# A change to a kernel

A Trainium2 kernel in raw Bass. Each change is traced through the code before it is run; then its result is given, and at the end why.

## The inputs

The reference program's inputs, by name, type and shape:

~~~text
L0_attn_x: float32 [2, 1024, 256]
L0_attn_W_in: float32 [1344, 256]
L0_attn_conv_w: float32 [768, 4]
L0_attn_dt_bias: float32 [64]
L0_attn_A_log: float32 [64]
L0_attn_D: float32 [64]
L0_attn_norm_w: float32 [512]
L0_attn_W_out: float32 [256, 512]
L0_ffn_w_gate: float32 [256, 8]
L0_ffn_w_gate_up: float32 [8, 256, 256]
L0_ffn_w_down: float32 [8, 128, 256]
L0_ffn_w_sh_gate_up: float32 [256, 1024]
L0_ffn_w_sh_down: float32 [512, 256]
L1_attn_w_qkv: float32 [768, 256]
L1_attn_b_qkv: float32 [768]
L1_attn_w_out: float32 [256, 256]
L1_attn_b_out: float32 [256]
L1_ffn_w1: float32 [1024, 256]
L1_ffn_b1: float32 [1024]
L1_ffn_w2: float32 [256, 1024]
L1_ffn_b2: float32 [256]
L2_attn_ln_scale: float32 [256]
L2_attn_ln_bias: float32 [256]
L2_attn_mix_k: float32 [256]
L2_attn_mix_v: float32 [256]
L2_attn_mix_r: float32 [256]
L2_attn_time_first: float32 [256]
L2_attn_time_decay: float32 [256]
L2_attn_Wk: float32 [256, 256]
L2_attn_Wv: float32 [256, 256]
L2_attn_Wr: float32 [256, 256]
L2_attn_Wo: float32 [256, 256]
L2_ffn_wq_gate: int32 [704, 256]
L2_ffn_s_gate: float32 [704]
L2_ffn_wq_up: int32 [704, 256]
L2_ffn_s_up: float32 [704]
L2_ffn_wq_down: int32 [256, 704]
L2_ffn_s_down: float32 [256]
L3_attn_ln1_g: float32 [256]
L3_attn_ln1_b: float32 [256]
L3_attn_ln2_g: float32 [256]
L3_attn_ln2_b: float32 [256]
L3_attn_tm_g: float32 [256]
L3_attn_tm_b: float32 [256]
L3_attn_time_decay: float32 [256]
L3_attn_time_first: float32 [256]
L3_attn_Wk: float32 [256, 256]
L3_attn_Wv: float32 [256, 256]
L3_attn_Wr: float32 [256, 256]
L3_attn_Wo: float32 [256, 256]
L3_attn_bo: float32 [256]
L3_attn_cm_g: float32 [256]
L3_attn_cm_b: float32 [256]
L3_attn_Wck: float32 [256, 1024]
L3_attn_Wcv: float32 [1024, 256]
L3_attn_Wcr: float32 [256, 256]
L3_ffn_router_weight: float32 [8, 256]
L3_ffn_router_bias: float32 [8]
L3_ffn_gate_up_proj: float32 [8, 256, 512]
L3_ffn_gate_up_proj_bias: float32 [8, 512]
L3_ffn_down_proj: float32 [8, 256, 256]
L3_ffn_down_proj_bias: float32 [8, 256]
~~~

## The kernel

This version passes the check below. Parts that the changes do not touch are left out, as marked.

~~~python
from contextlib import ExitStack
import concourse.bass as bass
from concourse import mybir
from concourse.alu_op_type import AluOpType as ALU
F32 = mybir.dt.float32
BF16 = mybir.dt.bfloat16
I32 = mybir.dt.int32
U32 = mybir.dt.uint32
ACT = mybir.ActivationFunctionType
AX = mybir.AxisListType
P = 128
BATCH, SEQ, DIM = 2, 1024, 256
TOKENS = BATCH * SEQ
TILES = TOKENS // P
GROUP = 512
GT = GROUP // P
HALVES = SEQ // GROUP
DK = DIM // P
HID, HEADS, HEAD_P, STATE, CONV_K = 512, 64, 8, 128, 4
# ... lines 20 to 47 left out
class Event:
    def __init__(self, sem, per, credit=0, base=0):
        self.sem, self.per, self.credit, self.base = sem, per, credit, base
    def grant(self, eng):
        eng.sem_inc(self.sem, self.credit)
    def done(self, trip, n=None):
        n = self.per - 1 if n is None else n
        return self.base + self.credit + trip * self.per + n + 1
    def room(self, trip, n=0):
        return self.base + trip * self.per + n + 1
# ... lines 58 to 61 left out
    def wait_room(self, pe, trip, n):
        pe.wait_ge(self.freed.sem, self.freed.room(trip, n))
    def wait_filled(self, eng, trip, n):
        eng.wait_ge(self.filled.sem, self.filled.done(trip, n))
# ... lines 66 to 70 left out
def layer0(nc, mem, ctx, io):
    sb, ps, sem = mem.scoped(ctx, "l0")
    BLK = 32
    NB = P // BLK
# ... lines 75 to 81 left out
    before = sb("before", [P, 1, P])
    after = sb("after", [P, P])
    lower = mem.lower
    exp_a = sb("exp_a", [P, HEADS])
    stats = sb("stats", [P, TILES, 6])
    moments = sb("moments", [P, TILES, 2])
    rstd = sb("rstd", [P, TILES])
    xa = mem.xa
# ... lines 90 to 102 left out
    rw = sb("rw", [P, 4, HID])
# ... lines 104 to 114 left out
    turn = sb("turn", [P, NB, BLK])
# ... lines 116 to 132 left out
    fill = flat[:, 0:P].rearrange("p (e t) -> p e t", e=N_EXP)
# ... lines 134 to 139 left out
    lg, rank, chosen, first = [t.rearrange("p (t e) -> p t e", e=N_EXP) for t in tables[0:4]]
    prior = tables[4]
# ... lines 142 to 193 left out
    jobs = Jobs(mem, banks, 1, order)
# ... lines 195 to 320 left out
        def mm(out, lhsT, rhs, start=True, stop=True, **kw):
            return nc.tensor.matmul(out, lhsT, rhs, start=start, stop=stop, **kw)
# ... lines 323 to 380 left out
                    last = nc.tensor.transpose(jobs.bank(("tx", f))[:, k * P:(k + 1) * P],
                                               xg[f % 3][:, k * P:(k + 1) * P], ident[:, :])
# ... lines 383 to 838 left out
    def _(dve):
# ... lines 840 to 844 left out
            jobs.free(nc.vector.tensor_tensor(xt, jobs.bank(("down", g, n)), xt, ALU.add), ("down", g, n))
# ... lines 846 to 855 left out
        def measure(n):
            for t in range(n * GT, (n + 1) * GT):
                nc.vector.bn_stats(stats[:, t, :], x[:, t, :])
            dve.drain()
            for t in range(n * GT, (n + 1) * GT):
                nc.vector.bn_aggr(moments[:, t, :], stats[:, t, :])
            dve.drain()
            tiles = slice(n * GT, (n + 1) * GT)
            nc.vector.tensor_scalar(moments[:, tiles, 1], moments[:, tiles, 1], 1e-5, None, ALU.add).then_inc(
                moments_ready.sem, 1)
# ... lines 866 to 1025 left out
        def next_state(g, c):
# ... lines 1027 to 1034 left out
            jobs.wait_filled(dve, 0, ("next", g, c))
            nc.vector.tensor_tensor(st[:, :], st[:, :], jobs.bank(("next", g, c)), ALU.add).then_inc(state_ready.sem, 1)
            jobs.free(dve.drain(), ("next", g, c))
# ... lines 1038 to 1055 left out
        def tile_step(f):
            if 0 <= f - 1 < MOE_TILES:
# ... lines 1058 to 1067 left out
                jobs.free(dve.drain(), ("gu", i))
# ... lines 1069 to 1075 left out
        def add(t):
            dve.wait_ge(moe.fetched[t], 16 * TOP_K)
            for i in range(TOP_K):
                dve.drain()
                last = nc.vector.scalar_tensor_tensor(out=x[:, t, :], in0=got[TOP_K * t + i],
                                                      scalar=share[:, i, t:t + 1], in1=x[:, t, :],
                                                      op0=ALU.mult, op1=ALU.add)
            last.then_inc(added.sem, 1)
# ... lines 1084 to 1119 left out
        normalise(0, xa).then_inc(xa_ready.sem, 1)
# ... lines 1121 to 1125 left out
        for n in range(1, GROUPS):
            normalise(n, xa[:, n * GT:(n + 1) * GT, :]).then_inc(xa_ready.sem, 1)
# ... lines 1128 to 1246 left out
    def bank(self, job):
        return self.banks[:, self.place[job][0], :]
    def wait_room(self, pe, trip, job):
        b, n = self.place[job]
        pe.wait_ge(self.freed[b].sem, self.freed[b].room(trip, n))
    def fill(self, last, job):
        last.then_inc(self.filled[self.place[job][0]].sem, 1)
    def wait_filled(self, eng, trip, job):
        b, n = self.place[job]
        eng.wait_ge(self.filled[b].sem, self.filled[b].done(trip, n))
    def free(self, last, job):
        last.then_inc(self.freed[self.place[job][0]].sem, 1)
HB_TILES = SEQ // P
FFN_BLK = 8
BIT_EPS = 1e-8
def layer1(nc, mem, ctx, io):
    sb, ps, sem = mem.scoped(ctx, "l1")
    x, ident, ones, col, row, w = mem.x, mem.ident, mem.ones, mem.col, mem.row, mem.l1
    stats = sb("stats", [P, TILES, 6])
    moments = sb("moments", [P, TILES, 2])
    rstd = sb("rstd", [P, TILES])
# ... lines 1268 to 1299 left out
    jobs = Jobs(mem, banks, BATCH, order)
# ... lines 1301 to 1319 left out
        def mm(out, lhsT, rhs, start=True, stop=True):
            return nc.tensor.matmul(out, lhsT, rhs, start=start, stop=stop)
# ... lines 1322 to 1395 left out
    def _(act):
        with act.Fori(0, BATCH) as b:
            for hf in range(HALVES):
# ... lines 1399 to 1402 left out
                for m in range(DK):
                    jobs.wait_filled(act, b, ("q", hf, m))
                    nc.scalar.activation(qT[:, m, half], jobs.bank(("q", hf, m)), ACT.Identity,
                                         bias=q_bias[:, m:m + 1]).then_inc(q_ready.sem, 1)
                    jobs.free(act.drain(), ("q", hf, m))
                for f in range(FFN_BLK):
                    jobs.wait_filled(act, b, ("f", hf, f))
                    nc.scalar.activation(hT[:, f, :], jobs.bank(("f", hf, f)), ACT.Gelu,
                                         bias=col("b1", f)).then_inc(h_ready.sem, 1)
                    jobs.free(act.drain(), ("f", hf, f))
            def turn(qt):
# ... lines 1414 to 1435 left out
    def _(pool):
        for n in range(1, TILES // GT):
            pool.wait_ge(moments_ready.sem, moments_ready.done(0, n))
            tiles = slice(n * GT, (n + 1) * GT)
            nc.gpsimd.tensor_tensor(rstd[:, tiles], moments[:, tiles, 1], mem.neg_half[:, tiles], ALU.pow).then_inc(
# ... lines 1441 to 1463 left out
    def _(dve):
        jobs.grant(dve)
        def statistics(n):
# ... lines 1467 to 1472 left out
            tiles = slice(n * GT, (n + 1) * GT)
            nc.vector.tensor_scalar(moments[:, tiles, 1], moments[:, tiles, 1], 1e-5, None, ALU.add).then_inc(
# ... lines 1475 to 1485 left out
        for b in range(BATCH):
            for hf in range(HALVES):
# ... lines 1488 to 1504 left out
                for t in range(GT // 2):
                    jobs.wait_filled(dve, b, ("d", hf, t))
                    xt = x[:, bass.ds(t0 + 2 * t, 2), :]
# ... lines 1508 to 1510 left out
            def turn(qt):
# ... lines 1512 to 1518 left out
            def project(qt):
# ... lines 1520 to 1523 left out
                xt = x[:, b * HB_TILES + qt, :]
# ... lines 1525 to 1546 left out
def layer2(nc, mem, ctx, io):
    sb, ps, sem = mem.scoped(ctx, "l2")
    x, ident, ones, col, row, w = mem.x, mem.ident, mem.ones, mem.col, mem.row, mem.l2
    groups = BATCH * HALVES
    stats = sb("stats", [P, TILES, 6])
    moments = sb("moments", [P, TILES, 2])
    rstd = sb("rstd", [P, TILES])
    above = sb("above", [P, TILES])
# ... lines 1555 to 1563 left out
    kk = sb("kk", [P, DK, GROUP])
    vv = sb("vv", [P, DK, GROUP])
    rr = sb("rr", [P, DK, GROUP])
# ... lines 1567 to 1569 left out
    e1 = sb("e1", [P, DK, GROUP])
    e2 = sb("e2", [P, DK, GROUP])
    c1, c2, c2v = mixed[:, 0, :, :], mixed[:, 1, :, :], mixed[:, 2, :, :]
    rw = e1
# ... lines 1574 to 1577 left out
    for g in range(groups):
# ... lines 1579 to 1582 left out
            names += [("o", g - 1, t) for t in range(GT // 2)]
        names += [("g", g, 3), ("u", g, 3)]
# ... lines 1585 to 1592 stand in the diff
    xn_ready = Event(sem("l2_xn_ready"), 1)
    x2_ready = Event(sem("l2_x2_ready"), 1)
# ... lines 1595 to 1597 left out
    mix_ready = Event(sem("l2_mix_ready"), 3)
    kvr_ready = Event(sem("l2_kvr_ready"), 6)
# ... lines 1600 to 1605 stand in the diff
    block = ctx.enter_context(nc.Block())
    @block.sync
# ... lines 1608 to 1611 left out
    def _(pe):
        def mm(out, lhsT, rhs, start=True, stop=True):
            return nc.tensor.matmul(out, lhsT, rhs, start=start, stop=stop)
        def turn(g, name, src):
# ... lines 1616 to 1637 left out
        def down(g):
            pe.wait_ge(h_ready.sem, h_ready.done(g))
            for t in range(GT // 2):
                jobs.wait_room(pe, 0, ("down", g, t))
# ... lines 1642 to 1648 left out
        def output(g):
            pe.wait_ge(rw_ready.sem, rw_ready.done(g))
            for t in range(GT // 2):
                jobs.wait_room(pe, 0, ("o", g, t))
                for i in range(2):
                    out = jobs.bank(("o", g, t))[:, i * DIM:(i + 1) * DIM]
                    tok = slice((2 * t + i) * P, (2 * t + i + 1) * P)
                    for k in range(DK):
                        last = mm(out, rw[:, k, tok], w.o[:, k, :], k == 0, k == DK - 1)
                jobs.fill(last, ("o", g, t))
        pe.wait_ge(w.sem, 16 * 8)
        for g in range(groups):
# ... lines 1661 to 1667 left out
            turn(g, "x2T", x2)
            hidden(g, 2)
            if g > 0:
                output(g - 1)
            hidden(g, 3)
            time_mix(g, 0, "k", w.k)
            time_mix(g, 1, "v", w.v)
            time_mix(g, 2, "r", w.r)
# ... lines 1676 to 1682 stand in the diff
            rows = q_rows(u)
            jobs.wait_filled(act, 0, ("g", g, u))
            act.wait_ge(h_ready.sem, h_ready.room(g, u))
            nc.scalar.activation(sg[0:rows, u % 2, :], jobs.bank(("g", g, u))[0:rows, :], ACT.Silu,
                                 scale=col("s_gate", u)[0:rows, :]).then_inc(silu_ready.sem, 1)
# ... lines 1688 to 1698 left out
        for g in range(groups):
# ... lines 1700 to 1705 left out
            nc.scalar.activation(x2T[:, 1, 1:], jobs.bank(("x2T", g, 1)), ACT.Identity, bias=col("ln_bias", 1),
                                 scale=col("ln_scale", 1)).then_inc(xT_act.sem, 1)
# ... lines 1708 to 1717 left out
            for n in range(DK):
                jobs.wait_filled(act, 0, ("r", g, n))
                nc.scalar.activation(rr[:, n, :], jobs.bank(("r", g, n)), ACT.Sigmoid).then_inc(kvr_ready.sem, 1)
# ... lines 1721 to 1723 left out
            for n, buf in enumerate((c1, c2, e2, e1)):
                act.wait_ge(arg_ready.sem, arg_ready.done(g, n))
# ... lines 1726 to 1731 stand in the diff
            pool.wait_ge(moments_ready.sem, moments_ready.done(0, n))
            tiles = slice(n * GT, (n + 1) * GT)
            nc.gpsimd.tensor_tensor(rstd[:, tiles], above[:, tiles], mem.neg_half[:, tiles], ALU.pow).then_inc(
                rstd_ready.sem, 1)
            pool.drain()
            nc.gpsimd.tensor_tensor(rstd2[:, tiles], moments[:, tiles, 1], rstd[:, tiles], ALU.mult)
            pool.drain()
            nc.gpsimd.tensor_tensor(rstd2[:, tiles], rstd2[:, tiles], rstd[:, tiles], ALU.mult)
            pool.drain()
            nc.gpsimd.tensor_scalar(rstd2[:, tiles], rstd2[:, tiles], 1e-5, None, ALU.add)
            pool.drain()
            nc.gpsimd.tensor_tensor(rstd2[:, tiles], rstd2[:, tiles], mem.neg_half[:, tiles], ALU.pow).then_inc(
                rstd2_ready.sem, 1)
        def skip(g):
# ... lines 1746 to 1751 stand in the diff
        skip(1)
# ... lines 1753 to 1759 stand in the diff
            for t in range(n * GT, (n + 1) * GT):
                nc.vector.bn_stats(stats[:, t, :], x[:, t, :])
            dve.drain()
            for t in range(n * GT, (n + 1) * GT):
                nc.vector.bn_aggr(moments[:, t, :], stats[:, t, :])
            dve.drain()
# ... lines 1766 to 1771 stand in the diff
                dve.wait_ge(skip_added.sem, skip_added.done(g - 1))
            for t in range(GT):
                at = g * GT + t
                last = nc.vector.tensor_scalar(xn[:, t, :], x[:, at, :], moments[:, at, 0:1], rstd[:, at:at + 1],
# ... lines 1776 to 1795 left out
        def add(name, g):
            if name == "down":
                dve.wait_ge(skip_added.sem, skip_added.done(g))
            for t in range(GT // 2):
                jobs.wait_filled(dve, 0, (name, g, t))
                xt = x[:, g * GT + 2 * t:g * GT + 2 * t + 2, :]
                last = nc.vector.tensor_tensor(xt, xt, jobs.bank((name, g, t)).rearrange(
                    "p (t d) -> p t d", t=2), ALU.add)
                jobs.free(last, (name, g, t))
            dve.drain()
        def mix(g, i, name):
# ... lines 1807 to 1819 left out
        def exponents(g):
# ... lines 1821 to 1830 left out
            nc.vector.tensor_tensor(c2[:, :, :], kk[:, :, :], pmax[:, :, 1:], ALU.subtract).then_inc(
# ... lines 1832 to 1840 left out
            nc.vector.tensor_tensor(e1[:, :, :], pmax[:, :, 0:GROUP], q[:, :, :], ALU.subtract).then_inc(
# ... lines 1842 to 1869 left out
        def invert(k):
            nc.vector.reciprocal(kk[:, k, :], kk[:, k, :])
        def gated(g):
            nc.vector.tensor_tensor(e1[:, :, :], e1[:, :, :], rr[:, :, :], ALU.mult)
            dve.drain()
            nc.vector.tensor_tensor(rw[:, :, :], e1[:, :, :], kk[:, :, :], ALU.mult).then_inc(rw_ready.sem, 1)
# ... lines 1876 to 1888 left out
        for g in range(groups):
# ... lines 1890 to 1897 left out
            if g > 0:
                gated(g - 1)
            take_x2T(g)
            mix(g, 0, "mix_k")
            hidden(g, 2)
            mix(g, 1, "mix_v")
            mix(g, 2, "mix_r")
            carry(g, x2T, 0.0)
# ... lines 1906 to 1911 stand in the diff
                norm(g + 1)
# ... lines 1913 to 1916 left out
                statistics(3)
# ... lines 1918 to 1929 stand in the diff
I_BLK = 2
CM_BLK = 8
GROUPS = TOKENS // GROUP
TOP_K = 2
MOE_TILES = (TOP_K * TOKENS - N_EXP) // P + N_EXP
def moe_slot(i):
    steps = []
    if i < MOE_TILES:
        steps.append(("gu", i))
# ... lines 1939 to 1949 left out
def layer3(nc, mem, ctx, io, out):
    sb, ps, sem = mem.scoped(ctx, "l3")
    x, ident, ones, col, row, w = mem.x, mem.ident, mem.ones, mem.col, mem.row, mem.l3
    stats = sb("stats", [P, GT, 6])
    moments = sb("moments", [P, GT, 2])
    rstd = sb("rstd", [P, GT])
    xn = mem.xa
    tmp = sb("tmp", [P, GT, DIM])
# ... lines 1958 to 1963 left out
    x2 = sb("x2", [P, GT, DIM])
# ... lines 1965 to 1974 stand in the diff
    rows_T = [xnT, mixT]
# ... lines 1976 to 1982 left out
    rank = sb("rank", [P, TILES, N_EXP])
# ... lines 1984 to 1986 left out
    prior = early[:, 0:P]
# ... lines 1988 to 2012 left out
    PAIRS = len(got) // TOP_K
# ... lines 2014 to 2028 stand in the diff
    for i in range(MOE_TILES + 2):
        PLAN += moe_slot(i) + beside.get(i, [])
    PLAN += [("fetch", t) for t in range(TILES)] + [("kc", 2)] + [("add", t) for t in range(2)]
    PLAN += [("vc", 2), ("turn_c", 3)] + [("add", t) for t in range(2, 6)] + [("kc", 3)]
    PLAN += [("add", t) for t in range(6, 12)] + [("vc", 3)] + [("add", t) for t in range(12, TILES)]
    names = []
    for step, n in PLAN:
        if step == "turn_x":
            names += [("xnT", n, k) for k in range(DK)]
        elif step == "route":
# ... lines 2039 to 2045 left out
        elif step in ("tx", "gu", "th", "dn"):
            names += [(step, n)]
        elif step == "time_row":
            names += [("time_row", n)]
        elif step == "turn":
            names += [("to", n, t) for t in range(GT // 2)]
        elif step == "turn_c":
            names += [("xc", n, k) for k in range(DK)]
        elif step == "kc":
            names += [("rc", n, t) for t in range(GT // 2)] + [("kc", n, f) for f in range(CM_BLK)]
# ... lines 2056 to 2062 stand in the diff
    rstd_ready = Event(mem.rstd_ready, len(norm_steps), base=3 * (TILES // GT))
    normed = [(step, n) for step, n in PLAN if step in ("nx", "nm", "nc")]
    normed_at = {step: i for i, step in enumerate(normed)}
    normed_ready = Event(sem("l3_normed_ready"), len(normed))
    turns = [(step, n) for step, n in PLAN if step in ("turn_x", "turn_l", "turn_c")]
# ... lines 2068 to 2074 left out
    rstd_l_ready = sem("l3_rstd_l_ready")
# ... lines 2076 to 2096 left out
    def _(sp):
# ... lines 2098 to 2110 left out
        for i in range(MOE_TILES + 2):
            if i + 3 < MOE_TILES:
                jobs.wait_filled(sp, 0, ("tx", i))
# ... lines 2114 to 2124 left out
    def _(pe):
        def mm(out, lhsT, rhs, start=True, stop=True):
            return nc.tensor.matmul(out, lhsT, rhs, start=start, stop=stop)
        def turn_all(name, g, src, t0):
            for k in range(DK):
                jobs.wait_room(pe, 0, (name, g, k))
                for t in range(GT):
                    last = nc.tensor.transpose(jobs.bank((name, g, k))[:, t * P:(t + 1) * P],
# ... lines 2133 to 2139 stand in the diff
            pe.wait_ge(turned_1.sem, turned_1.done(0, turned_at["turn_x", g]))
            jobs.wait_room(pe, 0, ("route", g))
            for t in range(GT):
                for k in range(DK):
                    last = mm(jobs.bank(("route", g))[:, N_EXP * t:N_EXP * (t + 1)], rows_T[g % 2][:, k, t * P:(t + 1) * P],
                              w.router[:, k, :], k == 0, k == DK - 1)
            jobs.fill(last, ("route", g))
        def dispatch(_):
# ... lines 2148 to 2153 left out
        def tx(i):
            pe.wait_ge(moe.xg_landed[i % 3], xg_base + 16 * (i // 3 + 1))
            jobs.wait_room(pe, 0, ("tx", i))
            for k in range(DK):
                last = nc.tensor.transpose(jobs.bank(("tx", i))[:, k * P:(k + 1) * P], xg[i % 3][:, k * P:(k + 1) * P],
                                           ident[:, :])
            jobs.fill(last, ("tx", i))
        expert = {}
        def gu(i):
# ... lines 2163 to 2166 left out
            jobs.wait_room(pe, 0, ("gu", i))
# ... lines 2168 to 2191 left out
        def turn_l(g):
            pe.wait_ge(normed_ready.sem, normed_ready.done(0, normed_at["nm", g]))
            turn_all("xl", g, tmp, 0)
        def mix(g):
            pe.wait_ge(turned_0.sem, turned_0.done(0, turned_at["turn_l", g]))
            pe.wait_ge(turned_1.sem, turned_1.done(0, turned_at["turn_l", g]))
# ... lines 2198 to 2206 left out
        def time_row(b):
            pe.wait_ge(vmix_ready.sem, vmix_ready.done(0, b))
            jobs.wait_room(pe, 0, ("time_row", b))
# ... lines 2210 to 2214 left out
        def turn(g):
# ... lines 2216 to 2225 left out
        def turn_c(g):
            pe.wait_ge(normed_ready.sem, normed_ready.done(0, normed_at["nc", g]))
            turn_all("xc", g, tmp, 0)
        def channel_in(g):
            pe.wait_ge(turned_0.sem, turned_0.done(0, turned_at["turn_c", g]))
            pe.wait_ge(turned_1.sem, turned_1.done(0, turned_at["turn_c", g]))
# ... lines 2232 to 2239 left out
            for f in range(CM_BLK):
                jobs.wait_room(pe, 0, ("kc", g, f))
# ... lines 2242 to 2245 left out
        def channel_out(g):
            pe.wait_ge(kc_ready.sem, kc_ready.done(0, (g + 1) * CM_BLK - 1))
            for t in range(GT // 2):
                jobs.wait_room(pe, 0, ("vc", g, t))
# ... lines 2250 to 2255 left out
        parts = {"turn_x": turn_x, "route": route, "dispatch": dispatch, "tx": tx, "gu": gu, "th": th, "dn": dn,
# ... lines 2257 to 2263 left out
    def _(act):
        def turn_x(g):
            if g > 1:
                jobs.wait_filled(act, 0, ("route", g - 2))
# ... lines 2268 to 2277 left out
        def weights(_):
            act.wait_ge(ranked.sem, 1)
            nc.scalar.activation(lg[:, :, :], lg[:, :, :], ACT.Exp).then_inc(dec_then_exp, 1)
        def turn_l(g):
            jobs.wait_filled(act, 0, ("xl", g, 1))
            act.wait_ge(mix_ready.sem, mix_ready.room(0, g))
            nc.scalar.activation(xlT[:, 1, 1:], jobs.bank(("xl", g, 1)), ACT.Identity, bias=col("tm_b", 1),
                                 scale=col("tm_g", 1)).then_inc(turned_1.sem, 1)
            jobs.free(act.drain(), ("xl", g, 1))
        def mix(g):
# ... lines 2288 to 2293 left out
        def tx(i):
            jobs.wait_filled(act, 0, ("tx", i))
            if i >= 2:
                jobs.wait_filled(act, 0, ("gu", i - 2))
            nc.scalar.activation(xgT[i % 2].rearrange("p k t -> p (k t)"), jobs.bank(("tx", i))[:, 0:DIM],
                                 ACT.Copy).then_inc(xgT_ready.sem, 1)
            jobs.free(act.drain(), ("tx", i))
        def sigmoid(i):
            act.wait_ge(g_ready.sem, g_ready.done(0, i))
            nc.scalar.activation(s_[:, :], g_[:, i % 2, :], ACT.Sigmoid, scale=ALPHA).then_inc(s_ready.sem, 1)
# ... lines 2304 to 2316 left out
        def scale(g):
# ... lines 2318 to 2321 left out
            for k in range(DK):
                last = nc.scalar.activation(toT[:, k, :], rT[:, k, hf * GROUP:(hf + 1) * GROUP], ACT.Copy,
                                            scale=ucol[:, k:k + 1])
            last.then_inc(to_ready.sem, 1)
            act.drain()
        def turn_c(g):
# ... lines 2328 to 2330 left out
            nc.scalar.activation(xcT[:, 1, 1:], jobs.bank(("xc", g, 1)), ACT.Identity, bias=col("cm_b", 1),
                                 scale=col("cm_g", 1)).then_inc(turned_1.sem, 1)
            jobs.free(act.drain(), ("xc", g, 1))
        def channel_in(g):
# ... lines 2335 to 2339 left out
            if g > 0:
                jobs.wait_filled(act, 0, ("vc", g - 1, GT // 2 - 1))
            for f in range(CM_BLK):
                jobs.wait_filled(act, 0, ("kc", g, f))
                nc.scalar.activation(kcT[:, f, :], jobs.bank(("kc", g, f)), ACT.Relu).then_inc(relu_ready.sem, 1)
                jobs.free(act.drain(), ("kc", g, f))
        parts = {"turn_x": turn_x, "dispatch": decays, "weights": weights, "turn_l": turn_l, "mix": mix,
# ... lines 2347 to 2351 left out
    def _(pool):
        def consts(_):
# ... lines 2354 to 2368 left out
        def power(step):
            def one(g):
                n = norm_at[step, g]
                pool.wait_ge(moments_ready.sem, moments_ready.done(0, n))
                nc.gpsimd.tensor_tensor(rstd[:, :], moments[:, :, 1], mem.neg_half[:, 0:GT], ALU.pow).then_inc(
                    rstd_ready.sem, 1)
            return one
        def power_x(g):
            tiles = slice(g * GT, (g + 1) * GT)
            pool.wait_ge(moments_ready.sem, moments_ready.done(0, norm_at["nx", g]))
# ... lines 2379 to 2392 stand in the diff
            for t in range(2 * g, 2 * g + 2):
                for i in range(TOP_K):
                    nc.gpsimd.indirect_dma_start(mem.slots_in, bass.IndirectOffsetOnAxis(slot_u[:, i, t:t + 1], 0),
                                                 xn[:, t, :], None).then_inc(moe.scattered, 16)
        def fetch(t):
# ... lines 2398 to 2402 left out
                pool.wait_ge(added.sem, added.done(0, t - PAIRS))
            for i in range(TOP_K):
# ... lines 2405 to 2411 stand in the diff
                parts[step](n)
    @block.vector
    def _(dve):
        def measure(src, eps):
            for t in range(GT):
                nc.vector.bn_stats(stats[:, t, :], src(t))
            dve.drain()
            for t in range(GT):
                nc.vector.bn_aggr(moments[:, t, :], stats[:, t, :])
            dve.drain()
            nc.vector.tensor_scalar(moments[:, :, 1], moments[:, :, 1], eps, None, ALU.add).then_inc(
                moments_ready.sem, 1)
# ... lines 2424 to 2438 left out
        def measure_x(g):
            tiles = range(g * GT, (g + 1) * GT)
# ... lines 2441 to 2448 left out
        def norm_x(g):
            dve.wait_ge(rstd_ready.sem, rstd_ready.done(0, norm_at["nx", g]))
# ... lines 2451 to 2453 left out
            last.then_inc(normed_ready.sem, 1)
        def route(g):
            jobs.wait_filled(dve, 0, ("route", g))
            last = nc.vector.tensor_tensor(lg[:, g * GT:(g + 1) * GT, :], jobs.bank(("route", g))[
                :, 0:GT * N_EXP].rearrange("p (t e) -> p t e", e=N_EXP), spread(row("router_bias"), 1, GT), ALU.add)
# ... lines 2459 to 2476 left out
        def dispatch(_):
# ... lines 2478 to 2524 left out
        def weights(_):
# ... lines 2526 to 2537 left out
        def bias(_):
# ... lines 2539 to 2546 left out
        def gu(i):
            bk = jobs.bank(("gu", i))
            jobs.wait_filled(dve, 0, ("gu", i))
# ... lines 2550 to 2553 left out
            jobs.free(dve.drain(), ("gu", i))
        def activate(i):
# ... lines 2556 to 2558 left out
            nc.vector.scalar_tensor_tensor(out=u_[:, i % 2, :], in0=u_[:, i % 2, :], scalar=1.0, in1=g_[:, i % 2, :],
# ... lines 2560 to 2566 stand in the diff
                                               op0=ALU.mult, op1=ALU.mult)
# ... lines 2568 to 2575 stand in the diff
            if g % HALVES == 0:
                nc.vector.memset(xlT[:, :, 0:1], 0.0)
# ... lines 2578 to 2580 left out
            dve.wait_ge(turned_1.sem, turned_1.done(0, turned_at["turn_l", g]))
# ... lines 2582 to 2589 left out
        def mix(g):
# ... lines 2591 to 2601 left out
        def time_row(b):
# ... lines 2603 to 2605 left out
            jobs.wait_filled(dve, 0, ("time_row", b))
            bo = COL_AT["bo"]
            nc.vector.tensor_tensor(ucol[:, :], jobs.bank(("time_row", b))[:, 0:DK], mem.cols[:, bo:bo + DK],
                                    ALU.add).then_inc(u_row_ready.sem, 1)
            jobs.free(dve.drain(), ("time_row", b))
        def turn(g):
# ... lines 2612 to 2619 left out
        def norm_o(g):
# ... lines 2621 to 2624 left out
        def norm_c(g):
            measure(lambda t: tmp[:, t, :], L3_EPS)
            normalise(norm_at["nc", g], lambda t: tmp[:, t, :], lambda t: tmp[:, t, :]).then_inc(normed_ready.sem, 1)
        def turn_c(g):
# ... lines 2629 to 2645 left out
        def channel_out(g):
            xg4 = x[:, g * GT:(g + 1) * GT, :]
            for t in range(GT // 2):
                jobs.wait_filled(dve, 0, ("vc", g, t))
                dve.wait_ge(rc_ready.sem, rc_ready.done(0, g * GT // 2 + t))
                rt = rc[:, 2 * t:2 * t + 2, :]
                last = nc.vector.tensor_tensor(rt, rt, jobs.bank(("vc", g, t)).rearrange("p (t d) -> p t d", t=2),
                                               ALU.mult)
# ... lines 2654 to 2657 left out
        def add(t):
            dve.wait_ge(moe.fetched[t % PAIRS], fetched_base + 16 * TOP_K * (t // PAIRS + 1))
            for i in range(TOP_K):
                last = nc.vector.scalar_tensor_tensor(out=x[:, t, :], in0=got[TOP_K * (t % PAIRS) + i],
                                                      scalar=share[:, i, t:t + 1], in1=x[:, t, :],
                                                      op0=ALU.mult, op1=ALU.add)
                if i + 1 < TOP_K:
# ... lines 2665 to 2671 stand in the diff
        tf = COL_AT["l3_time_first"]
        nc.vector.tensor_scalar(keep[:, :], mem.cols[:, tf:tf + DK], -1.0, 1.0, ALU.mult, ALU.add)
        dve.wait_ge(mem.row_ready, 16)
        for step, n in PLAN:
            if step in parts:
                parts[step](n)
class Named:
    pass
# ... lines 2680 to 2686 left out
class Memory(Named):
# ... lines 2688 to 2691 left out
        def sb(name, shape, dt=F32):
            return ctx.enter_context(nc.sbuf_tensor(f"{prefix}_{name}", shape, dt))
        def ps(name, shape, dt=F32):
            return ctx.enter_context(nc.psum_tensor(name, shape, dt))
        def sem(name):
            return self.ctx.enter_context(nc.semaphore(name))
        return sb, ps, sem
    def after_l0(self):
# ... lines 2700 to 2705 stand in the diff
        w.k, w.v, w.r, w.o = [take(DK, DIM) for _ in range(4)]
        w.gate, w.up = [take(DK, QH) for _ in range(2)]
        w.down = take(Q_BLK, DIM)
        w.sem = sem("w_l2")
        w = self.l3 = Named()
        w.sem, w.loads = sem("w_l3"), 9
        take = Taker(self.region_a)
        w.gate_up = take(N_EXP * DK, 2 * I_BLK * P)
        w.down = take(N_EXP * I_BLK, DIM)
# ... lines 2715 to 2720 left out
    def load_l2(self, sp, io):
# ... lines 2722 to 2726 left out
        down = w.down.bitcast(I32)
        sp.dma_start(down[:, 0:Q_BLK - 1, :], io["wq_downT"][0:full, :].rearrange("(k p) n -> p k n", p=P)).then_inc(
            w.sem, 16)
        sp.dma_start(down[0:QH - full, Q_BLK - 1, :], io["wq_downT"][full:QH, :]).then_inc(w.sem, 16)
# ... lines 2731 to 2750 left out
def start_up(mem):
    sb, _, sem = mem.scoped(mem.ctx, "all")
    mem.x = sb("x", [P, TILES, DIM])
    mem.ident = sb("ident", [P, P])
    mem.ones = sb("ones", [P, P])
    mem.neg_half = sb("neg_half", [P, TILES])
    mem.lower = sb("lower", [P, N_EXP, N_EXP])
    mem.cols = sb("cols", [P, N_COLS])
    mem.l0_rows = sb("l0_rows", [P, N_L0_ROWS])
    mem.x_ready, mem.col_ready = sem("x_ready"), sem("col_ready")
    mem.l0_row_ready, mem.row_ready = sem("l0_row_ready"), sem("row_ready")
    mem.moments_ready, mem.rstd_ready = sem("moments_ready"), sem("rstd_ready")
    mem.const_ready, mem.n_const = sem("const_ready"), 1
    mem.psum_filled = [sem(f"psum_filled{b}") for b in range(8)]
    mem.psum_freed = [sem(f"psum_freed{b}") for b in range(8)]
    mem.filled_base, mem.freed_base = [0] * 8, [0] * 8
# ... lines 2767 to 2773 left out
    mem.slots_in = mem.nc.dram_tensor("slots_in", (MOE_TILES * P, DIM), F32).ap()
    mem.slots_out = mem.nc.dram_tensor("slots_out", (MOE_TILES * P, DIM), F32).ap()
    mem.xa = sb("xa", [P, TILES, DIM])
    mem.region_a = sb("region_a", [P, 13088])
    mem.region_b = sb("region_b", [P, 6144])
# ... lines 2779 to 2783 left out
    w.down = take(L0_UNITS, DIM)
    w.out = take(Z_BLK, DIM)
    mem.v_bias, mem.q_bias = w.out[:, 0, :], take(1, DK)[:, 0, :]
# ... lines 2787 to 2790 left out
    mem.l0_e = take(4, 512).rearrange("p a (h i) -> p a h i", h=16)
    mem.l0_bc = take(4, 512).rearrange("p a (i h) -> p a i h", h=16)
# ... lines 2793 to 2795 left out
    l1.sem, l1.fold_sem = sem("w_l1"), sem("w_l1_fold")
# ... lines 2797 to 2799 left out
    def gu(u, k, i):
# ... lines 2801 to 2804 left out
    w.gu = gu
def build(nc, io, out):
    with ExitStack() as whole:
        mem = Memory(nc, whole)
# ... lines 2809 to 2817 left out
def lay_out(v):
# ... lines 2819 to 2829 left out
    parts = {
# ... lines 2831 to 2878 left out
~~~

## The check

Each version is built for the chip and then run in the instruction-level simulator with its race detector on. The run must end, and the outputs must be finite and agree with the reference within bounds. A version can fail by a data race, a semaphore race, a deadlock, NaN or inf, wrong values, a read of memory that it has not written, or a refusal by the build. The simulator fills memory that was never written with NaN and refuses most reads of bytes that still belong to an earlier tile. The race detector takes semaphore waits and drains, with what follows from them, as order. Queue order serves between TensorE's matmuls and transposes, except in the row-tile case below; on another engine it does not order a compute instruction's write after an earlier compute instruction's read, whatever the distance. It also counts as data races, when nothing orders them, two engines on one PSUM bank and 32-partition quadrant, reads included; two matmuls from different row tiles of one tiling mode into one bank and quadrant; and two Pool instructions in which different Q7 cores both read or both write the same 16 partitions, the cores being counted from each operand's start partition. A wait on an engine's compute instruction covers its earlier compute instructions. Most reads of SBUF or PSUM bytes last written under another tensor's name are refused, padding included.

## Change 1, to the kernel above

~~~diff
--- before.py
+++ after.py
@@ -1585,8 +1585,9 @@
         names += [(name, g, n) for name in ("k", "v", "r") for n in range(DK)]
         names += [(name, g, u) for u in (4, 5) for name in ("g", "u")]
         names += [("down", g, t) for t in range(GT // 2)]
-    names += [("o", groups - 1, t) for t in range(GT // 2)]
+    names += [("last", t) for t in range(GT)]
     jobs = Jobs(mem, banks, 1, [(n, i % 8) for i, n in enumerate(names)])
+    nxt = mem.next
     moments_ready = Event(mem.moments_ready, TILES // GT, base=2 * (TILES // GT))
     rstd_ready = Event(mem.rstd_ready, TILES // GT, base=2 * (TILES // GT))
     rstd2_ready = Event(sem("l2_rstd2_ready"), 1)
@@ -1600,6 +1601,9 @@
     arg_ready = Event(sem("l2_arg_ready"), 4)
     exp_ready = Event(sem("l2_exp_ready"), 4)
     rw_ready = Event(sem("l2_rw_ready"), 1)
+    rw_half = Event(sem("l2_rw_half"), DK)
+    next_measured = Event(sem("l2_next_measured"), groups - 1)
+    next_ready = sem("l2_next_ready")
     silu_ready = Event(sem("l2_silu_ready"), Q_BLK)
     h_ready = Event(sem("l2_h_ready"), Q_BLK, credit=2)
     decay_exp = sem("l2_decay_exp")
@@ -1676,7 +1680,15 @@
             hidden(g, 4)
             hidden(g, 5)
             down(g)
-        output(groups - 1)
+        for t in range(GT):
+            jobs.wait_room(pe, 0, ("last", t))
+        for k in range(DK):
+            pe.wait_ge(rw_half.sem, rw_half.done(0, k))
+            for t in range(GT):
+                last = mm(jobs.bank(("last", t))[:, 0:DIM], rw[:, k, t * P:(t + 1) * P], w.o[:, k, :],
+                          k == 0, k == DK - 1)
+                if k == DK - 1:
+                    jobs.fill(last, ("last", t))
     @block.scalar
     def _(act):
         def silu(g, u):
@@ -1726,6 +1738,12 @@
                 nc.scalar.activation(buf[:, :, :], buf[:, :, :], ACT.Exp).then_inc(exp_ready.sem, 1)
             if g + 1 < groups:
                 norm_again(g + 1)
+        for t in range(GT // 2):
+            jobs.wait_filled(act, 0, ("down", groups - 1, t))
+        act.wait_ge(next_ready, groups - 1)
+        for t in range((groups - 1) * GT):
+            nc.scalar.activation(mem.xa[:, t, :], x[:, t, :], ACT.Identity, bias=nxt.shift[:, t:t + 1],
+                                 scale=nxt.rstd[:, t:t + 1])
     @block.gpsimd
     def _(pool):
         def norm_power(n):
@@ -1746,6 +1764,21 @@
             pool.wait_ge(xn_ready.sem, xn_ready.done(g))
             xg = x[:, g * GT:(g + 1) * GT, :]
             nc.gpsimd.tensor_tensor(xg, xg, xn[:, :, :], ALU.add).then_inc(skip_added.sem, 1)
+        def next_power(n):
+            tiles = slice(n * GT, (n + 1) * GT)
+            pool.wait_ge(next_measured.sem, next_measured.done(0, n))
+            nc.gpsimd.tensor_tensor(nxt.rstd[:, tiles], nxt.above[:, tiles], mem.neg_half[:, tiles], ALU.pow)
+            pool.drain()
+            nc.gpsimd.tensor_tensor(nxt.shift[:, tiles], nxt.moments[:, tiles, 0], nxt.rstd[:, tiles], ALU.mult)
+            nc.gpsimd.tensor_tensor(nxt.rstd_l[:, tiles], nxt.moments[:, tiles, 1], nxt.rstd[:, tiles], ALU.mult)
+            pool.drain()
+            nc.gpsimd.tensor_scalar(nxt.shift[:, tiles], nxt.shift[:, tiles], -1.0, None, ALU.mult)
+            nc.gpsimd.tensor_tensor(nxt.rstd_l[:, tiles], nxt.rstd_l[:, tiles], nxt.rstd[:, tiles], ALU.mult)
+            pool.drain()
+            nc.gpsimd.tensor_scalar(nxt.rstd_l[:, tiles], nxt.rstd_l[:, tiles], 1e-12, None, ALU.add)
+            pool.drain()
+            nc.gpsimd.tensor_tensor(nxt.rstd_l[:, tiles], nxt.rstd_l[:, tiles], mem.neg_half[:, tiles], ALU.pow).then_inc(
+                next_ready, 1)
         norm_power(0)
         skip(0)
         norm_power(1)
@@ -1753,7 +1786,10 @@
         norm_power(2)
         norm_power(3)
         skip(2)
+        next_power(0)
         skip(3)
+        next_power(1)
+        next_power(2)
     @block.vector
     def _(dve):
         def statistics(n):
@@ -1766,6 +1802,16 @@
             tiles = slice(n * GT, (n + 1) * GT)
             nc.vector.tensor_scalar(above[:, tiles], moments[:, tiles, 1], 1e-5, None, ALU.add).then_inc(
                 moments_ready.sem, 1)
+        def measure_next(n):
+            for t in range(n * GT, (n + 1) * GT):
+                nc.vector.bn_stats(stats[:, t, :], x[:, t, :])
+            dve.drain()
+            for t in range(n * GT, (n + 1) * GT):
+                nc.vector.bn_aggr(nxt.moments[:, t, :], stats[:, t, :])
+            dve.drain()
+            tiles = slice(n * GT, (n + 1) * GT)
+            nc.vector.tensor_scalar(nxt.above[:, tiles], nxt.moments[:, tiles, 1], 1e-5, None, ALU.add).then_inc(
+                next_measured.sem, 1)
         def norm(g):
             dve.wait_ge(rstd_ready.sem, rstd_ready.done(0, g))
             if g > 0:
@@ -1906,6 +1952,7 @@
             hidden(g, 3)
             if g > 0:
                 add("o", g - 1)
+                measure_next(g - 1)
             exponents(g)
             hidden(g, 4)
             if g + 1 < groups:
@@ -1918,12 +1965,20 @@
             quotient(g)
             if g + 1 < groups:
                 take_xnT(g + 1)
-            add("down", g)
+                add("down", g)
         last = groups - 1
-        invert(0)
-        invert(1)
-        gated(last)
-        add("o", last)
+        for k in range(DK):
+            invert(k)
+            dve.drain()
+            nc.vector.tensor_tensor(e1[:, k, :], e1[:, k, :], rr[:, k, :], ALU.mult)
+            dve.drain()
+            nc.vector.tensor_tensor(rw[:, k, :], e1[:, k, :], kk[:, k, :], ALU.mult).then_inc(rw_half.sem, 1)
+        add("down", last)
+        for t in range(GT):
+            jobs.wait_filled(dve, 0, ("last", t))
+            xt = x[:, last * GT + t, :]
+            jobs.free(nc.vector.tensor_tensor(xt, xt, jobs.bank(("last", t))[:, 0:DIM], ALU.add), ("last", t))
+        dve.drain()
 L3_EPS = 1e-12
 LIMIT = 7.0
 ALPHA = 1.702
@@ -1965,10 +2020,7 @@
     xcT = sb("xcT", [P, DK, 1 + GROUP])
     rc = sb("rc", [P, GT, DIM])
     lmax = sb("lmax", [P, TILES])
-    moments_x = sb("moments_x", [P, TILES, 2])
-    rstd_x = sb("rstd_x", [P, TILES])
-    above = sb("above", [P, TILES])
-    rstd_l = sb("rstd_l", [P, TILES])
+    moments_x, above, rstd_x, rstd_l = mem.next.moments, mem.next.above, mem.next.rstd, mem.next.rstd_l
     pairs = TILES * N_EXP * N_EXP
     gt, eq = [b[:, 0:pairs].rearrange("p (t e f) -> p t e f", e=N_EXP, f=N_EXP)
               for b in (rc[:, :, :].rearrange("p t d -> p (t d)"), xcT[:, :, :].rearrange("p k n -> p (k n)"))]
@@ -2014,15 +2066,15 @@
     bias_d = nc.dram_tensor("l3_bias_rows", (3, N_EXP * (2 * I_BLK * P + DIM)), BF16).ap()
     n_gu = N_EXP * 2 * I_BLK * P
     banks = ps("l3_banks", [P, 8, GROUP])
-    PLAN = [("mx", 0), ("mx", 1), ("nx", 0), ("turn_x", 0), ("mx", 2), ("nx", 1), ("turn_x", 1), ("route", 0),
-            ("mx", 3), ("consts", 0), ("pl", 0), ("nx", 2), ("turn_x", 2), ("route", 1), ("nx", 3), ("turn_x", 3), ("route", 2),
-            ("route", 3), ("rank", 0), ("dispatch", 0), ("scatter", 0), ("nl", 0), ("bias", 0), ("nm", 0),
-            ("scatter", 1), ("turn_l", 0), ("nl", 1), ("mix", 0), ("scatter", 2), ("nm", 1), ("scatter", 3),
-            ("turn_l", 1), ("weights", 0), ("mix", 1), ("scatter", 4), ("scatter", 5), ("time_row", 0), ("scale", 0),
-            ("scatter", 6), ("turn", 0), ("no", 0), ("scatter", 7), ("nc", 0), ("tx", 0)]
+    PLAN = [("mx", 3), ("turn_x", 0), ("nx", 3), ("turn_x", 1), ("route", 0), ("nl", 0), ("turn_x", 2), ("route", 1),
+            ("mm", 0), ("turn_x", 3), ("consts", 0), ("pl", 0), ("route", 2), ("route", 3), ("rank", 0), ("nm", 0),
+            ("dispatch", 0), ("scatter", 0), ("turn_l", 0), ("bias", 0), ("nl", 1), ("mm", 1), ("mix", 0),
+            ("scatter", 1), ("nm", 1), ("scatter", 2), ("turn_l", 1), ("weights", 0), ("scatter", 3), ("mix", 1),
+            ("nl", 2), ("mm", 2), ("scatter", 4), ("time_row", 0), ("scale", 0), ("nm", 2), ("turn_l", 2),
+            ("scatter", 5), ("turn", 0), ("scatter", 6), ("no", 0), ("mix", 2), ("nc", 0), ("scatter", 7), ("tx", 0)]
     beside = {0: [("turn_c", 0)], 1: [("kc", 0), ("scale", 1)], 3: [("turn", 1)], 4: [("vc", 0), ("no", 1)],
-              5: [("nc", 1)], 6: [("turn_c", 1)], 7: [("kc", 1)], 8: [("nl", 2)], 9: [("nm", 2)],
-              10: [("vc", 1)], 11: [("turn_l", 2)], 12: [("mix", 2)], 13: [("nl", 3)], 14: [("nm", 3)],
+              5: [("nc", 1)], 6: [("turn_c", 1)], 7: [("kc", 1)],
+              10: [("vc", 1)], 13: [("nl", 3)], 14: [("mm", 3), ("nm", 3)],
               15: [("turn_l", 3)], 16: [("mix", 3)], 17: [("time_row", 1), ("scale", 2)], 18: [("turn", 2)],
               19: [("no", 2)], 21: [("nc", 2)], 23: [("turn_c", 2), ("scale", 3)], 25: [("turn", 3)],
               26: [("no", 3)], 28: [("nc", 3)]}
@@ -2056,7 +2108,7 @@
         elif step == "vc":
             names += [("vc", n, t) for t in range(GT // 2)]
     jobs = Jobs(mem, banks, 1, [(n, i % 8) for i, n in enumerate(names)])
-    measured = {"mx": "nx", "nm": "nm", "turn": "turn", "nc": "nc"}
+    measured = {"mx": "nx", "mm": "nm", "turn": "turn", "nc": "nc"}
     norm_steps = [(measured[step], n) for step, n in PLAN if step in measured]
     norm_at = {step: i for i, step in enumerate(norm_steps)}
     moments_ready = Event(mem.moments_ready, len(norm_steps), base=3 * (TILES // GT))
@@ -2133,7 +2185,8 @@
                                                src[:, t0 + t, k * P:(k + 1) * P], ident[:, :])
                 jobs.fill(last, (name, g, k))
         def turn_x(g):
-            pe.wait_ge(normed_ready.sem, normed_ready.done(0, normed_at["nx", g]))
+            if g == GROUPS - 1:
+                pe.wait_ge(normed_ready.sem, normed_ready.done(0, normed_at["nx", g]))
             turn_all("xnT", g, xn, g * GT)
         def route(g):
             pe.wait_ge(turned_0.sem, turned_0.done(0, turned_at["turn_x", g]))
@@ -2379,14 +2432,16 @@
             nc.gpsimd.tensor_tensor(rstd_x[:, tiles], above[:, tiles], mem.neg_half[:, 0:GT], ALU.pow).then_inc(
                 rstd_ready.sem, 1)
         def power_l(_):
+            tiles = slice((GROUPS - 1) * GT, TILES)
             pool.drain()
-            nc.gpsimd.tensor_tensor(rstd_l[:, :], moments_x[:, :, 1], rstd_x[:, :], ALU.mult)
+            nc.gpsimd.tensor_tensor(rstd_l[:, tiles], moments_x[:, tiles, 1], rstd_x[:, tiles], ALU.mult)
             pool.drain()
-            nc.gpsimd.tensor_tensor(rstd_l[:, :], rstd_l[:, :], rstd_x[:, :], ALU.mult)
+            nc.gpsimd.tensor_tensor(rstd_l[:, tiles], rstd_l[:, tiles], rstd_x[:, tiles], ALU.mult)
             pool.drain()
-            nc.gpsimd.tensor_scalar(rstd_l[:, :], rstd_l[:, :], L3_EPS, None, ALU.add)
+            nc.gpsimd.tensor_scalar(rstd_l[:, tiles], rstd_l[:, tiles], L3_EPS, None, ALU.add)
             pool.drain()
-            nc.gpsimd.tensor_tensor(rstd_l[:, :], rstd_l[:, :], mem.neg_half[:, 0:TILES], ALU.pow).then_inc(rstd_l_ready, 1)
+            nc.gpsimd.tensor_tensor(rstd_l[:, tiles], rstd_l[:, tiles], mem.neg_half[:, 0:GT], ALU.pow).then_inc(
+                rstd_l_ready, 1)
         def scatter(g):
             if g == 0:
                 pool.wait_ge(moe.slots_ready, 2)
@@ -2405,7 +2460,7 @@
                 nc.gpsimd.indirect_dma_start(got[TOP_K * (t % PAIRS) + i], None, mem.slots_out,
                                              bass.IndirectOffsetOnAxis(slot_u[:, i, t:t + 1], 0)).then_inc(
                     moe.fetched[t % PAIRS], 16)
-        parts = {"consts": consts, "mx": power_x, "pl": power_l, "nm": power("nm"),
+        parts = {"consts": consts, "mx": power_x, "pl": power_l, "mm": power("nm"),
                  "turn": power("turn"), "nc": power("nc"), "scatter": scatter, "fetch": fetch}
         for step, n in PLAN:
             if step in parts:
@@ -2560,7 +2615,8 @@
                                            op0=ALU.add, op1=ALU.mult).then_inc(h_ready.sem, 1)
             dve.drain()
         def norm_l(g):
-            dve.wait_ge(rstd_l_ready, 1)
+            if g == GROUPS - 1:
+                dve.wait_ge(rstd_l_ready, 1)
             for t in range(GT):
                 nc.vector.scalar_tensor_tensor(out=tmp[:, t, :], in0=xn[:, g * GT + t, :],
                                                scalar=rstd_l[:, g * GT + t:g * GT + t + 1], in1=row("ln1_g"),
@@ -2568,8 +2624,9 @@
             dve.drain()
             nc.vector.tensor_tensor(tmp[:, :, :], tmp[:, :, :], spread(row("ln1_b"), 1, GT), ALU.add)
             dve.drain()
+        def measure_m(g):
+            measure(lambda t: tmp[:, t, :], L3_EPS)
         def norm_m(g):
-            measure(lambda t: tmp[:, t, :], L3_EPS)
             normalise(norm_at["nm", g], lambda t: tmp[:, t, :], lambda t: tmp[:, t, :]).then_inc(normed_ready.sem, 1)
         def turn_l(g):
             jobs.wait_filled(dve, 0, ("xl", g, 0))
@@ -2665,7 +2722,7 @@
                     dve.drain()
             last.then_inc(added.sem, 1)
         parts = {"mx": measure_x, "nx": norm_x, "route": route, "rank": rank_all, "dispatch": dispatch, "weights": weights,
-                 "bias": bias, "gu": gu, "act": activate, "nl": norm_l, "nm": norm_m, "no": norm_o, "turn_l": turn_l, "mix": mix,
+                 "bias": bias, "gu": gu, "act": activate, "nl": norm_l, "mm": measure_m, "nm": norm_m, "no": norm_o, "turn_l": turn_l, "mix": mix,
                  "time_row": time_row, "turn": turn, "nc": norm_c, "turn_c": turn_c, "kc": channel_in, "vc": channel_out, "add": add}
         jobs.grant(dve)
         mix_ready.grant(dve)
@@ -2700,6 +2757,9 @@
         sb, _, sem = self.scoped(self.ctx, "mid")
         self.rows = sb("vector_rows", [P, N_ROWS])
         self.spare = sb("spare", [P, DIM])
+        n = self.next = Named()
+        n.moments, n.above = sb("next_moments", [P, TILES, 2]), sb("next_above", [P, TILES])
+        n.rstd, n.shift, n.rstd_l = [sb(f"next_{name}", [P, TILES]) for name in ("rstd", "shift", "rstd_l")]
         self.region_c = sb("region_c", [P, 4 * DK * DIM + 2 * DK * QH + Q_BLK * DIM])
         w = self.l2 = Named()
         take = Taker(self.region_c)
~~~

### Trace

1. The hunks, in order.
- Layer 2 names: the two ("o", 3, t) jobs become four ("last", t) jobs, with banks `i % 8`. `nxt = mem.next` is added.
- New semaphores: `rw_half` (per 2), `next_measured` (per 3), `next_ready`.
- PE tail: four banks, `k` outermost, waits on `rw_half`.
- ACT tail: waits on ("down", 3, t) and `next_ready >= 3`, then writes `mem.xa[:, 0..11]` from `x`, `nxt.shift` and `nxt.rstd`.
- Pool: `next_power(0..2)` writes `nxt.rstd`, `shift` and `rstd_l`.
- DVE: `measure_next(g-1)` follows `add("o", g-1)`. `add("down", 3)` moves into the tail. The tail splits by `k` and adds the "last" banks.
- Layer 3: `moments_x`, `above`, `rstd_x` and `rstd_l` alias `mem.next`. PLAN is reordered, and "nm" splits into "mm" and "nm".
- `turn_x` and `norm_l` wait only for g = 3. `power_l` covers tiles 12..15.
- `after_l0` gains five small SBUF tensors.

2. PE tail, banks. The four "last" names are consecutive, so they take four distinct banks. Each output is 256 fp32, which fits one bank. At k = 0 each bank gets `start`, and at k = 1 it accumulates. The Trainium skill, "PSUM — Partial Sum Buffer", confines the clearing to the bank that holds the output, so the interleaved groups do not disturb each other. Each job is filled once (k = 1) and freed once by the DVE add.

3. PE tail, deadlock? PE waits for room on four banks before `rw_half`. With i the index of ("last", 0), the previous users are the names i-8..i-5. The last eight names before i are r(3,0), r(3,1), g4, u4, g5, u5, down0 and down1. So the previous users are r0, r1, g4 and u4, not the "down" banks. These are freed in group 3's ordinary steps, before the DVE tail. The delayed `add("down", 3)` therefore blocks nothing. `rw_half.done(0,k)` = k+1, which the two increments meet in turn.

4. DVE tail. For k = 0 the order is invert, drain, `e1*rr`, drain, `rw = e1*kk`. For k = 1 the same steps touch the other half of the tensors, while PE reads `rw[:,0]`, which is disjoint. `add("down", 3)` writes x tiles 12..15 and ends in `dve.drain()`, so the "last" adds are ordered after it. Whether a drain stands between `quotient(3)` and `invert(0)` depends on the end of `quotient`, and lines 1842 to 1869 are left out. The drain of `add("down", 3)` used to stand there.

5. `measure_next(n)`. It reads x of group n after the drain in `add("o", n)`. It overwrites `stats` tiles 4n..4n+3, last read by `bn_aggr` in `statistics(n)`, which has a drain after it. Increments of `next_measured` give 1, 2, 3, matching `done(0,n)` = n+1.

6. Pool order, deadlock?
- `next_power(0)` sits after `skip(2)` and needs `measure_next(0)` in DVE's g = 1. That comes before `norm(2)`, which `skip(2)` already needed.
- `skip(3)` needs `norm(3)` in g = 2.
- `next_power(1)` and `next_power(2)` need g = 2 and g = 3.
- DVE waits on neither `next_power(1)` nor `next_power(2)` in layer 2, and on `skip(3)` only in `add("down", 3)`, in its tail, so no cycle forms.

7. Inside `next_power`. Each read-after-write pair has a drain between the two instructions: rstd → shift and rstd_l, then shift → shift, then rstd_l → rstd_l three times. The undrained neighbours write different tensors and share a read of `nxt.rstd`. All operands start at partition 0, so each Q7 core keeps its own 16 partitions. All operands are SBUF fp32. Consecutive calls use disjoint tiles.

8. ACT tail.
- `next_ready >= 3` follows the last Pool instruction of n = 2, which covers the earlier ones.
- Through `next_measured` = 3 it also follows DVE's adds into x tiles 0..11. The DVE tail writes only tiles 12..15.
- The value is x·rstd − mean·rstd, the plain normalisation.
- Is `mem.xa` still in use in layer 2? The declarations at lines 1555 to 1563, 1567 to 1569 and 1574 to 1577 are left out. The added wait on ("down", 3, t) covers all PE reads up to `down(3)`.
- The "down" fill counts cannot be passed early.
- The activations carry no increment, so layer 3's unwaited `turn_x(0..2)` relies on the block boundary, whose lines are not printed.

9. Layer 3 counts.
- `norm_steps` has 1 + 4 + 4 + 4 = 13 entries. Pool and DVE both key on "mx", "mm", "turn" and "nc".
- `normed` has 9 entries, with ("nx",3) at 0.
- `power_l` follows `power_x(3)` on Pool behind a drain. It uses shape [P,4] throughout.
- `norm_l(0..2)` reads `rstd_l` written in layer 2 under the same tensor name.

10. The measure/normalise split. The tensors `stats`, `moments` and `rstd` are shared. Between ("mm",g) and ("nm",g) the steps are:
- g = 0: turn_x 3, consts, pl, route, rank.
- g = 1: mix 0, scatter 1.
- g = 2: scatter 4, time_row 0, scale 0.

None of these calls `measure`. Between ("turn",0) and ("no",0) only a scatter stands.

11. `tmp`, DVE writes against PE reads. PE's `turn_l(g)` reads `tmp`. DVE's `turn_l(g)` opens with `jobs.wait_filled(dve, 0, ("xl", g, 0))` and later waits on `turned_1`, which follows ACT's wait on ("xl", g, 1). So ("nl",1) after ("turn_l",0) is ordered. ("nl",2) follows ("turn_l",1), and ("no",0) follows ("turn_l",2), in the same way. ("nl",3) at slot 13 follows ("turn_c",1) at slot 6.

12. `rows_T` and `gt`/`eq`. `rows_T = [xnT, mixT]`, and ("mix",0) still follows ("route",3). ("turn_l",0) follows dispatch on DVE. ACT's `turn_l(0)` follows DVE's `normed_ready` for ("nm",0), which is after rank but now before dispatch. Its write to `xlT[:,1,1:]` is safe unless `xlT` aliases dispatch scratch. The printed aliases use `rc` and `xcT`, and the remaining declarations are left out.

13. ("turn_l",2) and ("mix",2) now come early. Do they overwrite batch 0's data?
- `scale(g)` reads `rT[:, k, hf*GROUP:(hf+1)*GROUP]`, indexed by half only.
- ("mix",2) writes half 0. It comes after ("scale",0), which read half 0, and before ("scale",1), which reads half 1. These are disjoint.
- Is the write ordered after the read? `scale` ends in `act.drain()`. PE's ("turn",0) stands between the two and consumes `toT`.
- `ucol` changes only at ("time_row",1), slot 17, after ("scale",1).
- ("time_row",0) comes before ("mix",2), so batch 0's sums are consumed first. The bodies of `mix` and `time_row` are left out.
- ACT's `mix_ready.room(0,2)` = 3 needs ("turn_l",1), which comes earlier.
- ("mix",3) writes half 1 at slot 16, well after ("scale",1).

14. Space. The five tensors were 320 B per partition in layer 3 and are now 384 B in the "mid" scope, which also spans layers 1 and 2. The total cannot be formed. Three semaphores are added.

15. Weighing. No printed line shows a fault that is certain. The possible ones are all races and all rest on unprinted lines: `quotient(3)` against `invert(0)` (step 4), the early ("mix",2) and `xlT` (steps 12 and 13), and the block boundary (step 8). The riskiest new access is ACT's write of `mem.xa` from x and `nxt`. It is closed by `act.wait_ge(next_ready, groups - 1)` and the wait on ("down", 3, t). The forecast is a pass, with a data race as the main alternative.

Verdict before the run: it passes the check (chance of passing: 57 in 100).

### Result

The version passed the check.

## Why change 1 passed

A near version failed with a data race:

~~~text
RaceCondition: Single-core race (core 0)
READ(l2_e1) without proper synchronization with prior op WRITE(l2_e1) which is DVE instruction #1232, but this READ is only synchronized with DVE instructions through #1231.
Prior Instruction I-11350 : DVE TensorTensor out=[dt.float32@l2_e1_set:[[1024, 128], [1, 1024]]] in=[dt.float32@l2_e1_set:[[1024, 128], [1, 1024]], dt.float32@l2_e2_set:[[1024, 128], [1, 1024]]] op=AluOpType.add 
Current Instruction I-11354 : DVE TensorTensor out=[dt.float32@l2_e1_set:[[1024, 128], [1, 512]]] in=[dt.float32@l2_e1_set:[[1024, 128], [1, 512]], dt.float32@l2_rr_set:[[1024, 128], [1, 512]]] op=AluOpType.mult 
~~~

From that version to this one:

~~~diff
--- before.py
+++ after.py
@@ -1970,4 +1970,5 @@
         for k in range(DK):
             invert(k)
+            dve.drain()
             nc.vector.tensor_tensor(e1[:, k, :], e1[:, k, :], rr[:, k, :], ALU.mult)
             dve.drain()
~~~

The weak place is the start of layer 2's DVE tail. In the old kernel `add("down", g)` followed `quotient(g)` for every group, and its closing `dve.drain()` ordered all earlier writes before `gated(last)` read `e1`. The change moves that call under `if g + 1 < groups`, so group 3 loses the drain. The `dve.drain()` after `invert(k)` replaces it: at k = 0 it stands before `tensor_tensor(e1[:, k, :], e1[:, k, :], rr[:, k, :], ALU.mult)`.

The near version lacks that line. I-11350 adds `l2_e2` into all 1024 elements of `l2_e1` (2 × 512), likely in `quotient(3)`, whose body is not printed. I-11354 is the 512-element multiply by `l2_rr`. It is the k = 0 trip, since the k = 1 multiply follows the loop's other drain. The write is DVE #1232, and the read was ordered only through #1231.

The rule comes from the check and the message: a read on VectorE needs a drain or wait covering the earlier write, and queue order did not serve. The Trainium skill, "VectorE: DVE Perf Modes", agrees that a same-engine read-after-write is unsafe, but reports that one intervening DVE op removed the stale read in its measurements. `invert(0)` is such an op, so the message is stricter than the page. Behaviour on a chip: not run.

The trace in hindsight. Step 4 found the lost drain but aimed the doubt at `invert(0)`; it never credited the drain after `invert(k)` with ordering `e1`. Step 15 named ACT's write of `mem.xa` riskiest, while the near version failed on `e1`.

False steps:
- Step 7, undrained neighbours "share a read of `nxt.rstd`": only the first pair does; the `tensor_scalar` on `nxt.shift` does not read it.
- Step 14, "The five tensors were 320 B": four were (128 + 3 × 64); five now take 384 B.

Steps 4, 8, 12 and 13 rested on left-out lines. The pass settles their doubts (`invert(0)`, block boundary, `xlT`, early ("mix",2)) for the simulator only.

To carry over. When a call that ends in `dve.drain()` is moved or skipped for the last loop trip, list the VectorE reads and writes before its old place and those after it on the same bytes, and find the drain or wait that now stands between each pair in which one is a write.
